# A change to a kernel

A Trainium2 kernel in raw Bass. Each change is traced through the code before it is run; then its result is given, and at the end why.

## The inputs

The reference program's inputs, by name, type and shape:

~~~text
x: float32 [8, 128, 512]
ctx_4096: float32 [8, 128, 512]
mask_BxSxS2_ff1: float32 [8, 128, 128]
g_xattn: float32 [2]
g_ffn: float32 [2]
L0_ffn_w_gate: float32 [1376, 512]
L0_ffn_w_up: float32 [1376, 512]
L0_ffn_w_down: float32 [512, 1376]
L1_xattn_wq: float32 [512, 4096]
L1_xattn_wk: float32 [512, 1024]
L1_xattn_wv: float32 [512, 1024]
L1_xattn_wo: float32 [4096, 512]
L1_ffn_W_base: float32 [512, 512]
L1_ffn_b_base: float32 [512]
L1_ffn_W_router: float32 [8, 512]
L1_ffn_b_router: float32 [8]
L1_ffn_lora_A: float32 [8, 512, 16]
L1_ffn_lora_B: float32 [8, 16, 512]
~~~

## The kernel

This version passes the check below. Parts that the changes do not touch are left out, as marked.

~~~python
from contextlib import ExitStack
import concourse.bass as bass
from concourse import mybir
from concourse.alu_op_type import AluOpType as ALU
ACT = mybir.ActivationFunctionType
F32 = mybir.dt.float32
F32R = mybir.dt.float32r
BF16 = mybir.dt.bfloat16
FP8 = mybir.dt.float8e4
I32 = mybir.dt.int32
AX_X = mybir.AxisListType.X
P = 128
B = 8
S = 128
T = B * S
D = 512
C = D // P
HQ, G, DH = 32, 8, 128
R = HQ // G
HALF = T // 2
# ... lines 21 to 24 left out
E, RANK = 8, 16
# ... lines 26 to 31 left out
def build(nc, x, ctx_in, mask, g_xattn, g_ffn, w_gate, w_up, w_down, wq, wk, wv, wo,
# ... lines 33 to 37 left out
    with root:
        def sem(name):
            return root.enter_context(nc.semaphore(name))
        def alloc(stack, name, shape, dt):
            return stack.enter_context(nc.sbuf_tensor(name, shape, dt))
        def bank(stack, name, shape, dt):
            return stack.enter_context(nc.psum_tensor(name, shape, dt))
        tab = alloc(root, "tab", [P, 3, P], F32)
        ident, cos_t, sin_t = tab[:, 0, :], tab[:, 1, :], tab[:, 2, :]
        ident16 = alloc(root, "ident16", [P, P], BF16)
        gates = alloc(root, "gates", [P, 4], F32)
        tg = alloc(root, "tg", [P, 4], F32)
        neg_half = alloc(root, "neg_half", [P, 1], F32)
        x_res = alloc(root, "x_res", [P, B, D], F32)
        mask_lim = alloc(root, "mask_lim", [P, B, S], F32)
        xT_hi = alloc(root, "xT_hi", [P, C, T], F32R)
        xT_lo = alloc(root, "xT_lo", [P, C, T], F32R)
# ... lines 55 to 58 left out
        xn = alloc(root, "xn", [P, D], F32)
# ... lines 60 to 63 left out
        s_dve = sem("s_dve")
        s_var, s_root, s_rstd, s_applied = sem("s_var"), sem("s_root"), sem("s_rstd"), sem("s_applied")
        def product3(pe, out_ap, lhs, rhs, start=True, stop=True):
            pe.matmul(out_ap, lhs[0], rhs[0], start=start, stop=False)
            pe.matmul(out_ap, lhs[0], rhs[1], start=False, stop=False)
            return pe.matmul(out_ap, lhs[1], rhs[0], start=False, stop=stop)
        def need(eng, s, value):
            if not isinstance(value, int) or value > 0:
                eng.wait_ge(s, value)
        dve_n = [0]
        def mark(ins):
            dve_n[0] += 1
            ins.then_inc(s_dve, 1)
            return dve_n[0]
        def link(dve, ins):
            dve.wait_ge(s_dve, mark(ins))
        def by_chunk(ap):
            return ap.rearrange("p (c s) -> p c s", c=C)
        ln_n = [0, 0, 0]
        ln_slot = [[0, 0], [0, 0]]
        def ln_stats(dve, src, slot=0):
            need(dve, s_rstd, ln_slot[0][slot])
            link(dve, dve.bn_stats(stats[:, slot, :], src))
            link(dve, dve.bn_aggr(mv[:, slot, :], stats[:, slot, :]))
            dve.tensor_scalar(ve[:, slot, 0:1], mv[:, slot, 1:2], EPS, None, ALU.add).then_inc(s_var, 1)
            dve.tensor_scalar(ve[:, slot, 1:2], mv[:, slot, 0:1], -1.0, None, ALU.mult).then_inc(s_var, 1)
            ln_n[0] += 1
            ln_slot[0][slot] = ln_n[0]
        def ln_root(pool, slot=0):
            need(pool, s_applied, ln_slot[1][slot])
            ln_n[1] += 1
            ln_slot[1][slot] = ln_n[1]
            pool.wait_ge(s_var, 2 * ln_n[1])
            pool.tensor_tensor(rn[:, slot, 0:1], ve[:, slot, 0:1], neg_half[:, :], ALU.pow).then_inc(s_root, 1)
            pool.wait_ge(s_root, ln_n[1])
            pool.tensor_tensor(rn[:, slot, 1:2], ve[:, slot, 1:2], rn[:, slot, 0:1], ALU.mult).then_inc(s_rstd, 1)
        def ln_apply(act, src, dst, slot=0):
            ln_n[2] += 1
            act.wait_ge(s_rstd, ln_n[2])
            act.activation(dst, src, ACT.Identity, bias=rn[:, slot, 1:2], scale=rn[:, slot, 0:1]).then_inc(s_applied, 1)
        with ExitStack() as mid:
            wguT = alloc(mid, "wguT", [P, 2, C, INTER], BF16)
            wdT = alloc(mid, "wdT", [P, IC, D], BF16)
            with ExitStack() as st:
# ... lines 108 to 132 left out
                bt = bank(st, "a_bt", [P, 512], F32)
# ... lines 134 to 147 left out
                blk = st.enter_context(nc.Block())
# ... lines 149 to 166 left out
                def _(sp):
# ... lines 168 to 222 left out
                def _(pool):
                    pool.memset(neg_half[:, :], -0.5).then_inc(s_const, 1)
                    pool.wait_ge(s_const, 1)
                    def to_units(t):
                        pool.wait_ge(s_wsc, t + 1)
                        need(pool, s_wq, t - 1)
                        pool.tensor_tensor(w_view(w_u[:, t % 2, :], t), w_view(w_raw[:, t % 3, :], t),
                                           scale_view(w_rs[:, t % 3, :], t), ALU.mult).then_inc(s_wu, 1)
                    to_units(0)
                    for t in range(STEPS):
                        if t < B:
                            ln_root(pool)
                        if t + 1 < NT:
                            to_units(t + 1)
                        u = t - KV0
                        if 0 <= u < UNITS:
                            pool.wait_ge(s_kswap, u + 1)
                            need(pool, s_krot, u)
                            pool.tensor_tensor(by_batch(k_t2), by_batch(k_swap), over_batches(sin_t), ALU.mult).then_inc(s_kt2, 1)
                            pool.wait_ge(s_kt2, u + 1)
                            pool.wait_ge(s_kt1, u + 1)
                            need(pool, s_kst, 16 * u)
                            pool.tensor_tensor(k_rot[:, :], k_t1[:, :], k_t2[:, :], ALU.add).then_inc(s_krot, 1)
                        if t < NT:
                            pool.wait_ge(s_wr, t + 1)
                            need(pool, s_wT, t - 1)
                            pool.tensor_tensor(w_view(w_q[:, t % 2, :], t), w_view(w_u[:, t % 2, :], t),
                                               scale_view(w_s[:, t % 3, :], t), ALU.mult).then_inc(s_wq, 1)
                @blk.scalar
                def _(act):
# ... lines 253 to 313 left out
                def _(dve):
# ... lines 315 to 320 left out
                    def split_ctx_lo(b):
                        dve.wait_ge(s_cthi, b + 1)
                        toks = slice(b * P, (b + 1) * P)
# ... lines 324 to 434 left out
                def _(pe):
                    pe.wait_ge(s_tab, 16)
                    for t in range(STEPS):
# ... lines 438 to 451 left out
                        if 0 <= u < UNITS:
# ... lines 453 to 457 left out
                            toks = slice((u8 % 2) * HALF, (u8 % 2 + 1) * HALF)
# ... lines 459 to 466 left out
                        if 0 <= u < UNITS:
                            pe.wait_ge(s_kvlo, 8 * c8 + 8)
                            need(pe, s_vev, u)
                            toks = slice(u8 * P, (u8 + 1) * P)
# ... lines 471 to 474 left out
                        if 0 <= b1 < B:
# ... lines 476 to 478 left out
                            toks = slice(b1 * P, (b1 + 1) * P)
# ... lines 480 to 499 left out
            with ExitStack() as st:
# ... lines 501 to 527 left out
                blk = st.enter_context(nc.Block())
# ... lines 529 to 537 left out
                def _(pool):
                    def input_units(b):
                        pool.wait_ge(s_xsc, b + 1)
                        need(pool, s_x8, b)
                        pool.tensor_tensor(to_blocks(x_w[:, :]), to_blocks(xn[:, :]), over_block(xs, 2, D), ALU.mult).then_inc(s_xw, 1)
                    def input_back(b):
                        pool.wait_ge(s_x8, b + 1)
                        need(pool, s_xqT, b)
                        pool.tensor_tensor(to_blocks(x_q[:, :]), to_blocks(x_8[:, :]), over_block(xs, 1, D), ALU.mult).then_inc(s_xq, 1)
                    def inner_units(b):
                        pool.wait_ge(s_isc, b + 1)
                        need(pool, s_i8, b)
                        pool.tensor_tensor(to_blocks(i_w[:, :]), to_blocks(inter[:, :]), over_block(is_, 2, INTER),
                                           ALU.mult).then_inc(s_iw, 1)
                    def inner_back(b):
                        pool.wait_ge(s_i8, b + 1)
                        need(pool, s_iqT, b)
                        pool.tensor_tensor(to_blocks(i_q[:, :]), to_blocks(i_8[:, :]), over_block(is_, 1, INTER),
                                           ALU.mult).then_inc(s_iq, 1)
                    ln_root(pool, 0)
                    input_units(0)
                    input_back(0)
                    for s in range(B + 1):
                        if s + 1 < B:
                            ln_root(pool, 0)
                        if s >= 1:
                            inner_back(s - 1)
                        if s + 1 < B:
                            input_units(s + 1)
                            input_back(s + 1)
                        if s < B:
                            inner_units(s)
                        if s >= 1:
                            ln_root(pool, 1)
                @blk.vector
                def _(dve):
# ... lines 574 to 578 left out
                    def input_max(b):
                        dve.wait_ge(s_applied, input_norms(b))
                        need(dve, s_xq, b)
                        return mark(dve.tensor_reduce(xs[:, 0, :], to_blocks(xn[:, :]), AX_X, ALU.max, apply_absolute_value=True))
                    def input_scale(a):
                        dve.wait_ge(s_dve, a)
# ... lines 585 to 590 left out
                    def gate_up(s, i):
# ... lines 592 to 595 left out
                        dve.tensor_tensor(inter[:, o:o + n], sil[:, q % 2, 0:n], gu[q % 2][1][:, 0:n], ALU.mult).then_inc(s_mul, 1)
# ... lines 597 to 604 left out
                    for s in range(B + 2):
# ... lines 606 to 624 left out
                        if s >= 2:
                            b = s - 2
                            dve.wait_ge(s_n2hi, b + 1)
                            toks = slice(b * P, (b + 1) * P)
                            dve.tensor_tensor(xT_lo[:, :, toks], by_chunk(bn2[:, :]), xT_hi[:, :, toks].bitcast(F32),
                                              ALU.subtract).then_inc(s_n2lo, 1)
                        if 1 <= s <= B:
                            b = s - 1
                            dve.wait_ge(s_dn, b + 1)
                            dve.scalar_tensor_tensor(x_res[:, b, :], bd[:, :], tg[:, 2:3], x_res[:, b, :],
                                                     ALU.mult, ALU.add).then_inc(s_res1, 1)
# ... lines 636 to 638 left out
                def _(act):
# ... lines 640 to 642 left out
                    def x_from_psum(b):
                        act.wait_ge(s_xqT, b + 1)
                        need(act, s_gu, 3 * b)
                        act.activation(x_qT[:, :, :], by_chunk(bxt), ACT.Copy).then_inc(s_xqTc, 1)
# ... lines 647 to 654 left out
                    for s in range(B + 2):
# ... lines 656 to 665 left out
                        if 1 <= s <= B:
# ... lines 667 to 669 left out
                            act.activation(i_qT[:, 0:8, :], bit[0][:, :].rearrange("p (c s) -> p c s", c=8), ACT.Copy)
                            act.activation(i_qT[:, 8:10, :], bit[1][:, 0:256].rearrange("p (c s) -> p c s", c=2), ACT.Copy)
                            act.activation(i_qT[0:ILAST, 10, :], bit[1][0:ILAST, 256:384], ACT.Copy).then_inc(s_iqTc, 1)
                        if s + 1 < B:
                            x_from_psum(s + 1)
                        if s >= 2:
                            b = s - 2
                            act.wait_ge(s_n2T, b + 1)
                            act.activation(xT_hi[:, :, b * P:(b + 1) * P], by_chunk(bn2[:, :]), ACT.Copy).then_inc(s_n2hi, 1)
                @blk.tensor
                def _(pe):
# ... lines 681 to 686 left out
                    for s in range(B + 2):
# ... lines 688 to 715 left out
                        if s >= 2:
                            b = s - 2
                            pe.wait_ge(s_applied, output_norms(b))
                            if b:
                                pe.wait_ge(s_n2lo, b)
                            for c in range(C):
                                last = pe.transpose(bn2[:, c * P:(c + 1) * P], xn2[:, c * P:(c + 1) * P], ident)
                            last.then_inc(s_n2T, 1)
        with ExitStack() as st:
            WIN = 16
            NWIN = G * B // WIN
# ... lines 727 to 731 left out
            wo_raw = alloc(st, "wo_raw", [P, 2, D], F32)
            wo_hi = alloc(st, "wo_hi", [P, 2, R, D], F32R)
            wo_lo = alloc(st, "wo_lo", [P, 2, R, D], F32R)
# ... lines 735 to 747 left out
            b_s = [bank(st, f"c_s{i}", [P, 512], F32) for i in range(2)]
            b_q = [bank(st, f"c_q{i}", [P, 512], F32) for i in range(2)]
            b_pt = bank(st, "c_pt", [P, 512], F32)
            b_ot = bank(st, "c_ot", [P, 512], F32)
            b_o = [bank(st, f"c_o{i}", [P, 512], F32) for i in range(2)]
            s_kv = [sem("s_kv0"), sem("s_kv1")]
            s_wqraw = [sem("s_wqraw0"), sem("s_wqraw1")]
            s_woraw = [sem("s_woraw0"), sem("s_woraw1")]
            s_wqhi, s_wqlo, s_wohi, s_wolo = (sem(n) for n in ("s_wqhi", "s_wqlo", "s_wohi", "s_wolo"))
# ... lines 757 to 762 stand in the diff
                return not (last and j > LAST)
# ... lines 764 to 770 stand in the diff
                b = j % 8
                more = not (last and j >= 8)
                return (8 * k + 4 * (j // 8 + 1), b - 1 if more and 1 <= b <= 4 else None,
                        b - 4 if more and b >= 4 else None, (j // 8 + 1) % 2)
            def run_steps(eng, step):
                step(0, 0, False)
                step(0, 1, False)
# ... lines 778 to 785 stand in the diff
                    sp.dma_start(wq_raw[:, slot, :, :],
                                 wq[:, bass.ds((g * R + h) * DH, DH)].rearrange("(c p) n -> p c n", p=P))\
                      .then_inc(s_wqraw[slot], 16)
# ... lines 789 to 800 left out
                        need(sp, s_wolo, w0 + h - 1)
                        load_wo(h % 2, g, h)
                query_weights(0, 0, 0)
# ... lines 804 to 812 stand in the diff
                        query_weights(g, w, 2)
                        sp.wait_ge(s_o, 16 * k + 8 * j + 1)
                        load_kv((1 + j) % 2, g)
                        if not last:
                            query_weights(g + 1, w + R, 0)
                        output_weights(g, w, 2)
                        if not last:
                            output_weights(g + 1, w + R, 0)
# ... lines 821 to 826 stand in the diff
                    pool.wait_ge(s_qswap, u + 1)
                    need(pool, s_qrot, u)
                    pool.tensor_tensor(q_t2[:, :].rearrange("p (b s) -> p b s", s=S),
                                       q_swap[:, :].rearrange("p (b s) -> p b s", s=S),
                                       sin_t.unsqueeze(1).broadcast_to([P, B // 2, S]), ALU.mult).then_inc(s_qt2, 1)
                def normalise(n):
                    pool.wait_ge(s_ri, n + 1)
                    need(pool, s_pT, n)
                    pool.tensor_tensor(pn[:, :, :], pr[:, :, :], rinv[:, :].unsqueeze(2).broadcast_to([P, R, S]),
                                       ALU.mult).then_inc(s_nrm, 1)
                def step(k, j, last):
                    n = WIN * k + j
                    if with_scores(j, last):
# ... lines 840 to 847 stand in the diff
                def wq_split(w, h):
                    act.wait_ge(s_wqraw[h % 2], 8 * w + 16 - 8 * (h % 2))
                    act.activation(wq_hi[:, h, :, :], wq_raw[:, h % 2, :, :], ACT.Copy).then_inc(s_wqhi, 1)
                def wo_split(w, h, par):
                    act.wait_ge(s_woraw[h % 2], 8 * w + 16 - 8 * (h % 2))
                    act.activation(wo_hi[:, par, h, :], wo_raw[:, h % 2, :], ACT.Copy).then_inc(s_wohi, 1)
                def swap(u, par):
                    act.wait_ge(s_qmm, u + 1)
                    need(act, s_qt2, u)
                    act.activation(q_swap[0:64, :], b_q[par][64:128, :], ACT.Copy)
                    act.activation(q_swap[64:128, :], b_q[par][0:64, :], ACT.Copy).then_inc(s_qswap, 1)
# ... lines 859 to 865 left out
                def back(m):
                    act.wait_ge(s_pT, m + 1)
                    act.activation(pT[:, :, :], by_chunk(b_pt[:, :]), ACT.Copy).then_inc(s_pTc, 1)
                def out_hi(m, par):
                    act.wait_ge(s_oT, m + 1)
# ... lines 871 to 876 stand in the diff
                        wq_split(w + wq_head, wq_head)
                    if wo_head is not None:
                        wo_split(w + wo_head, wo_head, par)
                    if with_output(j, last):
                        back(n - 1)
                    if with_scores(j, last):
# ... lines 883 to 888 stand in the diff
                    wq_split(h, h)
                for h in range(R):
# ... lines 891 to 897 stand in the diff
                    dve.wait_ge(s_wqhi, w + 1)
                    dve.tensor_tensor(wq_lo[:, h, :, :], wq_raw[:, h % 2, :, :], wq_hi[:, h, :, :].bitcast(F32),
                                      ALU.subtract).then_inc(s_wqlo, 1)
                def wo_split(w, h, par):
                    dve.wait_ge(s_wohi, w + 1)
                    dve.tensor_tensor(wo_lo[:, par, h, :], wo_raw[:, h % 2, :], wo_hi[:, par, h, :].bitcast(F32),
                                      ALU.subtract).then_inc(s_wolo, 1)
                def cos_part(u, par):
                    dve.wait_ge(s_qswap, u + 1)
                    need(dve, s_qrot, u)
                    dve.tensor_tensor(q_t1[:, :].rearrange("p (b s) -> p b s", s=S),
                                      b_q[par][:, :].rearrange("p (b s) -> p b s", s=S),
                                      cos_t.unsqueeze(1).broadcast_to([P, B // 2, S]), ALU.mult).then_inc(s_qt1, 1)
                def rotate(u, half, h):
                    dve.wait_ge(s_qt1, u + 1)
                    dve.wait_ge(s_qt2, u + 1)
                    dve.tensor_tensor(qT[:, half, h, :], q_t1[:, :], q_t2[:, :], ALU.add).then_inc(s_qrot, 1)
                def mask_and_max(n, par, b):
                    dve.wait_ge(s_sc, n + 1)
                    need(dve, s_ex, n)
                    dve.tensor_tensor(sc_m[:, :, :], by_chunk(b_s[par][:, :]),
                                      mask_lim[:, b, :].unsqueeze(1).broadcast_to([P, R, S]), ALU.min).then_inc(s_msk, 1)
                    dve.wait_ge(s_msk, n + 1)
                    dve.tensor_reduce(nmax[:, 0, :], sc_m[:, :, :], AX_X, ALU.max).then_inc(s_mx0, 1)
                    dve.wait_ge(s_mx0, n + 1)
                    dve.tensor_scalar(nmax[:, 1, :], nmax[:, 0, :], -L1_SCALE, None, ALU.mult).then_inc(s_mx, 1)
                def recip(n):
                    dve.wait_ge(s_ex, n + 1)
                    need(dve, s_nrm, n)
                    dve.reciprocal(rinv[:, :], rsum[:, :]).then_inc(s_ri, 1)
                def out_lo(m, par):
                    dve.wait_ge(s_ohi, m + 1)
                    dve.tensor_tensor(oT_lo[:, par, :, :], by_chunk(b_ot[:, :]), oT_hi[:, par, :, :].bitcast(F32),
                                      ALU.subtract).then_inc(s_olo, 1)
                def residual(m, par, b):
                    dve.wait_ge(s_o, m + 1)
                    dve.scalar_tensor_tensor(x_res[:, b, :], b_o[par][:, :], tg[:, 1:2], x_res[:, b, :],
                                             ALU.mult, ALU.add).then_inc(s_acc, 1)
                def step(k, j, last):
                    n = WIN * k + j
                    w, wq_head, wo_head, par = splits(k, j, last)
                    if wq_head is not None:
                        wq_split(w + wq_head, wq_head)
                    if wo_head is not None:
                        wo_split(w + wo_head, wo_head, par)
                    if with_scores(j, last):
                        mask_and_max(n, j % 2, j % 8)
# ... lines 945 to 957 stand in the diff
                    wo_split(h, h, 0)
# ... lines 959 to 965 stand in the diff
                    pe.wait_ge(s_qrot, q_ready)
                    pe.wait_ge(s_kv[g2], kv_ready)
                    for h in range(R):
                        last = pe.matmul(b_s[par][:, h * S:(h + 1) * S], qT[:, b // 4, h, (b % 4) * S:(b % 4 + 1) * S],
                                         kt_sb[:, g2, b * S:(b + 1) * S], start=True, stop=True)
                    last.then_inc(s_sc, 1)
                def queries(u, par, half, h, w):
                    pe.wait_ge(s_wqlo, w)
                    need(pe, s_qt1, u - 1)
                    toks = slice(half * HALF, (half + 1) * HALF)
                    for c in range(C):
                        last = product3(pe, b_q[par][:, :], (wq_hi[:, h, c, :], wq_lo[:, h, c, :]),
                                        (xT_hi[:, c, toks], xT_lo[:, c, toks]), c == 0, c == C - 1)
                    last.then_inc(s_qmm, 1)
                def transposes(m):
                    pe.wait_ge(s_nrm, m + 1)
                    for h in range(R):
                        last = pe.transpose(b_pt[:, h * S:(h + 1) * S], pn[:, h, :], ident)
                    last.then_inc(s_pT, 1)
                def weigh_v(m, g2, b):
                    pe.wait_ge(s_pTc, m + 1)
                    need(pe, s_olo, m)
                    pe.matmul(b_ot[:, :], v_sb[:, g2, b, :], pT[:, :, :], start=True, stop=True).then_inc(s_oT, 1)
                def project(m, par, g2, w):
                    pe.wait_ge(s_olo, m + 1)
                    pe.wait_ge(s_wolo, w)
                    pe.wait_ge(s_acc, m + 1)
                    for h in range(R):
                        last = product3(pe, b_o[par][:, :], (oT_hi[:, par, h, :], oT_lo[:, par, h, :]),
                                        (wo_hi[:, g2, h, :], wo_lo[:, g2, h, :]), h == 0, h == R - 1)
                    last.then_inc(s_o, 1)
                def step(k, j, last):
                    n = WIN * k + j
                    if with_scores(j, last):
                        scores(n, j % 2, j % 8, j // 8 % 2, 16 * k + 8 * (j // 8) + 4 * (j % 8 // 4) + 4,
# ... lines 1001 to 1006 stand in the diff
                    if with_output(j, last):
# ... lines 1008 to 1186 stand in the diff
def shape_table():
    import numpy as np
    inv = (1.0 / np.float32(10000.0) ** (np.arange(0, DH, 2, dtype=np.float32) / np.float32(DH))).astype(np.float32)
    ang = np.arange(S, dtype=np.float32)[:, None] * inv[None, :]
    cos, sin = np.cos(ang).T, np.sin(ang).T
    return np.concatenate([np.eye(P), np.concatenate([cos, cos]), np.concatenate([-sin, sin])], axis=1).astype(np.float32)
def kernel(**inputs):
# ... lines 1194 to 1205 left out
    args.append(nc.dram_tensor("out_0_dram", (B, S, D), F32, kind="ExternalOutput").ap())
# ... lines 1207 to 1209 left out
~~~

## The check

Each version is built for the chip and then run in the instruction-level simulator with its race detector on. The run must end, and the outputs must be finite and agree with the reference within bounds. A version can fail by a data race, a semaphore race, a deadlock, NaN or inf, wrong values, a read of memory that it has not written, or a refusal by the build. The simulator fills memory that was never written with NaN and refuses most reads of bytes that still belong to an earlier tile.

## Change 1, to the kernel above

~~~diff
--- before.py
+++ after.py
@@ -757,6 +757,36 @@
             s_qmm, s_qswap, s_qt1, s_qt2, s_qrot = (sem(n) for n in ("s_qmm", "s_qswap", "s_qt1", "s_qt2", "s_qrot"))
             s_sc, s_msk, s_mx0, s_mx, s_ex, s_ri, s_nrm = (sem(n) for n in ("s_sc", "s_msk", "s_mx0", "s_mx", "s_ex", "s_ri", "s_nrm"))
             s_pT, s_pTc, s_oT, s_ohi, s_olo, s_o, s_acc = (sem(n) for n in ("s_pT", "s_pTc", "s_oT", "s_ohi", "s_olo", "s_o", "s_acc"))
+            ER = E * RANK
+            NRT = E + ER
+            GRP = B // 2
+            wb_raw = alloc(st, "wb_raw", [P, C, D], F32)
+            wb_hi = alloc(st, "wb_hi", [P, C, D], F32R)
+            wb_lo = alloc(st, "wb_lo", [P, C, D], F32R)
+            wr_raw = alloc(st, "wr_raw", [E, D], F32)
+            ra = alloc(st, "ra", [P, C, NRT], F32)
+            ra_hi = alloc(st, "ra_hi", [P, C, NRT], F32R)
+            ra_lo = alloc(st, "ra_lo", [P, C, NRT], F32R)
+            lb = alloc(st, "lb", [P, D], F32)
+            bias_b = alloc(st, "bias_b", [P, D], F32)
+            bias_r = alloc(st, "bias_r", [P, E], F32)
+            kvec = alloc(st, "kvec", [P, GRP, E], F32)
+            going = alloc(st, "going", [P, GRP, E], F32)
+            z = alloc(st, "z", [P, 7, GRP, E], F32)
+            per_tok = alloc(st, "per_tok", [P, 4, GRP], F32)
+            hw = alloc(st, "hw", [P, GRP, E, RANK], F32)
+            hwT = alloc(st, "hwT", [P, GRP, P], F32)
+            b_lg = [b_s[0], b_s[1], b_pt, b_ot]
+            b_hw = [b_s[0], b_pt]
+            b_x, b_y = b_q[0], b_q[1]
+            s_dw, s_dr, s_da, s_db, s_dbias = (sem(n) for n in ("s_dw", "s_dr", "s_da", "s_db", "s_dbias"))
+            s_wbT, s_wbhi, s_wblo, s_rT, s_rTc, s_rahi, s_ralo = (
+                sem(n) for n in ("s_wbT", "s_wbhi", "s_wblo", "s_rT", "s_rTc", "s_rahi", "s_ralo"))
+            s_n3T, s_n3hi, s_n3lo, s_xb = (sem(n) for n in ("s_n3T", "s_n3hi", "s_n3lo", "s_xb"))
+            s_lg, s_hw, s_hT, s_hTc, s_base, s_y, s_lora, s_yo = (
+                sem(n) for n in ("s_lg", "s_hw", "s_hT", "s_hTc", "s_base", "s_y", "s_lora", "s_yo"))
+            s_out, s_kvec, s_gbias = sem("s_out"), sem("s_kvec"), sem("s_gbias")
+            NORMS = 3 * B
             blk = st.enter_context(nc.Block())
             LAST = WIN - 1
             def with_scores(j, last):
@@ -764,7 +794,7 @@
             def with_output(j, last):
                 return j >= 1 and not (last and j - 1 > LAST)
             def with_projection(j, last):
-                return j >= 2
+                return j >= 2 and not (last and j - 2 > LAST)
             def with_unit(j, last):
                 return not (last and j + 4 > LAST)
             def splits(k, j, last):
@@ -778,8 +808,13 @@
                 with eng.Fori(0, NWIN - 1) as k:
                     for j in range(2, WIN + 2):
                         step(k, j, False)
-                for j in range(2, WIN + 2):
+                for j in range(2, END):
                     step(NWIN - 1, j, True)
+            J_NORM, J_TRANS, J_BASE = 10, 11, 12
+            J_GROUP0, J_GROUP1 = WIN + 1, WIN + 3
+            END = J_BASE + B
+            def batch_at(j, last, first):
+                return j - first if last and 0 <= j - first < B else None
             @blk.sync
             def _(sp):
                 def load_wq(slot, g, h):
@@ -804,9 +839,17 @@
                 load_kv(0, 0)
                 output_weights(0, 0, 0)
                 query_weights(0, 0, 2)
+                sp.dma_start(wb_raw[:, :, :], W_base.rearrange("(o p) n -> p o n", p=P)).then_inc(s_dw, 16)
+                sp.dma_start(wr_raw[:, :], W_router).then_inc(s_dr, 16)
                 output_weights(0, 0, 2)
                 query_weights(1, R, 0)
                 output_weights(1, R, 0)
+                for e in range(E):
+                    sp.dma_start(ra[:, :, E + e * RANK:E + (e + 1) * RANK],
+                                 lora_A[e].rearrange("(c p) r -> p c r", p=P)).then_inc(s_da, 16)
+                sp.dma_start(lb[:, :], lora_B.rearrange("e r o -> (e r) o")).then_inc(s_db, 16)
+                sp.dma_start(bias_b[:, :], b_base.rearrange("(a n) -> a n", a=1).broadcast_to([P, D])).then_inc(s_dbias, 16)
+                sp.dma_start(bias_r[:, :], b_router.rearrange("(a n) -> a n", a=1).broadcast_to([P, E])).then_inc(s_dbias, 16)
                 def window(k, last):
                     for j in range(1 if last else 2):
                         g, w = 2 * k + 1 + j, 8 * k + R * (1 + j)
@@ -821,6 +864,10 @@
                 with sp.Fori(0, NWIN - 1) as k:
                     window(k, False)
                 window(NWIN - 1, True)
+                for b in range(B):
+                    sp.wait_ge(s_yo, b + 1)
+                    sp.dma_start(out[b], x_res[:, b, :]).then_inc(s_out, 16)
+                sp.wait_ge(s_out, 16 * B)
             @blk.gpsimd
             def _(pool):
                 def sin_part(u):
@@ -840,8 +887,21 @@
                         normalise(n)
                     if with_unit(j, last):
                         sin_part(n + 4)
+                    b = batch_at(j, last, J_TRANS)
+                    if b is not None:
+                        pool.wait_ge(s_applied, NORMS + b + 1)
+                        pool.tensor_tensor(x_res[:, b, :], x_res[:, b, :], bias_b[:, :], ALU.add).then_inc(s_xb, 1)
+                    if batch_at(j, last, J_NORM) is not None:
+                        ln_root(pool)
                 for u in range(4):
                     sin_part(u)
+                for e in range(E):
+                    pool.memset(kvec[:, :, e], float(e + 1))
+                pool.memset(going[:, :, 0], 0.0)
+                pool.memset(going[:, :, 1:E], 1.0).then_inc(s_kvec, 1)
+                pool.wait_ge(s_dbias, 32)
+                pool.tensor_tensor(bias_b[:, :], bias_b[:, :], tg[:, 3:4].broadcast_to([P, D]), ALU.mult).then_inc(s_gbias, 1)
+                pool.wait_ge(s_gbias, 1)
                 run_steps(pool, step)
             @blk.scalar
             def _(act):
@@ -871,6 +931,10 @@
                     act.activation(oT_hi[:, par, :, :], by_chunk(b_ot[:, :]), ACT.Copy).then_inc(s_ohi, 1)
                 def step(k, j, last):
                     n = WIN * k + j
+                    b = batch_at(j, last, J_TRANS)
+                    if b is not None:
+                        need(act, s_n3T, b)
+                        ln_apply(act, x_res[:, b, :], xn[:, :])
                     w, wq_head, wo_head, par = splits(k, j, last)
                     if wq_head is not None:
                         act.wait_ge(s_qmm, 8 * (2 * k + j // 8) + 4 + wq_head + 1)
@@ -883,6 +947,9 @@
                         exps(n)
                     if with_unit(j, last):
                         swap(n + 4, j % 2)
+                    if b is not None:
+                        act.wait_ge(s_n3T, b + 1)
+                        act.activation(xT_hi[:, :, b * P:(b + 1) * P], by_chunk(b_x[:, :]), ACT.Copy).then_inc(s_n3hi, 1)
                     if with_output(j, last):
                         out_hi(n - 1, (j - 1) % 2)
                 for h in range(R):
@@ -891,7 +958,19 @@
                     wo_split(h, h, 0)
                 for u in range(4):
                     swap(u, u % 2)
+                act.wait_ge(s_rT, 1)
+                act.activation(ra[:, :, 0:E], b_ot[:, 0:C * E].rearrange("p (c e) -> p c e", c=C), ACT.Copy).then_inc(s_rTc, 1)
+                for c in range(C):
+                    act.wait_ge(s_wbT, c + 1)
+                    act.activation(wb_hi[:, c, :], b_o[c % 2][:, :], ACT.Copy).then_inc(s_wbhi, 1)
+                act.wait_ge(s_rTc, 1)
+                act.wait_ge(s_da, 16 * E)
+                act.activation(ra_hi[:, :, :], ra[:, :, :], ACT.Copy).then_inc(s_rahi, 1)
                 run_steps(act, step)
+                for g in range(2):
+                    act.wait_ge(s_hT, g + 1)
+                    need(act, s_lora, GRP * g)
+                    act.activation(hwT[:, :, :], by_chunk(b_hw[g][:, :]), ACT.Copy).then_inc(s_hTc, 1)
             @blk.vector
             def _(dve):
                 def wq_split(w, h):
@@ -945,13 +1024,82 @@
                         recip(n)
                     if with_unit(j, last):
                         cos_part(n + 4, j % 2)
+                    b = batch_at(j, last, J_TRANS)
+                    if b is not None and j < WIN + 1:
+                        input_lo(b)
                     if with_output(j, last):
                         out_lo(n - 1, (j - 1) % 2)
                     if with_unit(j, last):
                         rotate(n + 4, (j + 4) % 8 // 4, (j + 4) % 4)
                     if with_projection(j, last):
                         residual(n - 2, j % 2, (j - 2) % 8)
-                dve.drain().then_inc(s_acc, 2)
+                    if batch_at(j, last, J_NORM) is not None:
+                        ln_stats(dve, x_res[:, j - J_NORM, :])
+                    if b is not None and j >= WIN + 1:
+                        input_lo(b)
+                    if last and j == J_GROUP0:
+                        sparsemax(0)
+                    if last and j == J_GROUP1:
+                        sparsemax(1)
+                    if batch_at(j, last, J_BASE) is not None:
+                        base(j - J_BASE)
+                def input_lo(b):
+                    dve.wait_ge(s_n3hi, b + 1)
+                    toks = slice(b * P, (b + 1) * P)
+                    dve.tensor_tensor(xT_lo[:, :, toks], by_chunk(b_x[:, :]), xT_hi[:, :, toks].bitcast(F32),
+                                      ALU.subtract).then_inc(s_n3lo, 1)
+                def base(b):
+                    dve.wait_ge(s_base, b + 1)
+                    dve.wait_ge(s_xb, b + 1)
+                    dve.scalar_tensor_tensor(x_res[:, b, :], b_y[:, :], tg[:, 3:4], x_res[:, b, :], ALU.mult, ALU.add).then_inc(s_y, 1)
+                def lora(b):
+                    dve.wait_ge(s_lora, b + 1)
+                    dve.wait_ge(s_y, b + 1)
+                    dve.scalar_tensor_tensor(x_res[:, b, :], b_o[b % 2][:, :], tg[:, 3:4], x_res[:, b, :],
+                                             ALU.mult, ALU.add).then_inc(s_yo, 1)
+                def sparsemax(g):
+                    zl, zs, zc, kz, sup, on, w = (z[:, i] for i in range(7))
+                    count, total, inv, tau = (per_tok[:, i, :] for i in range(4))
+                    def flat(ap):
+                        return ap.rearrange("p b e -> p (b e)")
+                    def over_experts(ap):
+                        return ap.unsqueeze(2).broadcast_to([P, GRP, E])
+                    dve.wait_ge(s_lg, g + 1)
+                    for i in range(2):
+                        lg = b_lg[2 * g + i][:, 0:2 * NRT].rearrange("p (b n) -> p b n", b=2)
+                        a = mark(dve.tensor_tensor(zl[:, 2 * i:2 * i + 2, :], lg[:, :, 0:E],
+                                                   bias_r[:, :].unsqueeze(1).broadcast_to([P, 2, E]), ALU.add))
+                    dve.wait_ge(s_dve, a)
+                    for b in range(GRP):
+                        a = mark(dve.max(zs[:, b, :], zl[:, b, :]))
+                    dve.wait_ge(s_dve, a)
+                    mark(dve.tensor_tensor_scan(flat(zc), flat(going[:, :, :]), flat(zs), 0.0, ALU.mult, ALU.add))
+                    link(dve, dve.tensor_tensor(kz, zs, kvec[:, :, :], ALU.mult))
+                    link(dve, dve.scalar_tensor_tensor(flat(sup), flat(kz), 1.0, flat(zc), ALU.add, ALU.is_gt))
+                    link(dve, dve.tensor_reduce(count, sup, AX_X, ALU.add))
+                    mark(dve.reciprocal(inv, count))
+                    link(dve, dve.tensor_tensor(on, kvec[:, :, :], over_experts(count), ALU.is_equal))
+                    link(dve, dve.tensor_tensor(on, on, zc, ALU.mult))
+                    link(dve, dve.tensor_reduce(total, on, AX_X, ALU.add))
+                    link(dve, dve.scalar_tensor_tensor(tau, total, 1.0, inv, ALU.subtract, ALU.mult))
+                    link(dve, dve.tensor_tensor(w, zl, over_experts(tau), ALU.subtract))
+                    link(dve, dve.tensor_scalar(w, w, 0.0, None, ALU.max))
+                    need(dve, s_hT, g)
+                    for i in range(2):
+                        lg = b_lg[2 * g + i][:, 0:2 * NRT].rearrange("p (b n) -> p b n", b=2)
+                        for b in range(2):
+                            dve.tensor_tensor(hw[:, 2 * i + b, :, :], lg[:, b, E:NRT].rearrange("p (e r) -> p e r", e=E),
+                                              w[:, 2 * i + b, :].unsqueeze(2).broadcast_to([P, E, RANK]),
+                                              ALU.mult).then_inc(s_hw, 1)
+                def last_weights():
+                    for c in range(C):
+                        dve.wait_ge(s_wbhi, c + 1)
+                        dve.tensor_tensor(wb_lo[:, c, :], b_o[c % 2][:, :], wb_hi[:, c, :].bitcast(F32),
+                                          ALU.subtract).then_inc(s_wblo, 1)
+                    dve.drain().then_inc(s_acc, 2)
+                    dve.wait_ge(s_rahi, 1)
+                    dve.tensor_tensor(ra_lo[:, :, :], ra[:, :, :], ra_hi[:, :, :].bitcast(F32), ALU.subtract).then_inc(s_ralo, 1)
+                    dve.wait_ge(s_kvec, 1)
                 for h in range(R):
                     wq_split(h, h)
                 for h in range(R):
@@ -959,7 +1107,10 @@
                 for u in range(4):
                     cos_part(u, u % 2)
                     rotate(u, 0, u)
+                last_weights()
                 run_steps(dve, step)
+                for b in range(B):
+                    lora(b)
             @blk.tensor
             def _(pe):
                 def scores(n, par, b, g2, q_ready, kv_ready):
@@ -1001,6 +1152,11 @@
                                32 * (k + j // 8 // 2 + 1))
                     if with_output(j, last):
                         transposes(n - 1)
+                    bt, bb = batch_at(j, last, J_TRANS), batch_at(j, last, J_BASE)
+                    if bt is not None and j <= WIN:
+                        transpose_input(bt)
+                    if bb is not None and j <= WIN:
+                        base(bb)
                     if with_unit(j, last):
                         i = j + 4
                         queries(n + 4, j % 2, i % 8 // 4, i % 4, 8 * k + 4 * (i // 8) + i % 4 + 1)
@@ -1008,179 +1164,75 @@
                         weigh_v(n - 1, (j - 1) // 8 % 2, (j - 1) % 8)
                     if with_projection(j, last):
                         project(n - 2, j % 2, (j - 2) // 8 % 2, 8 * k + 4 * ((j - 2) // 8) + 4)
+                    if bt is not None and j > WIN:
+                        transpose_input(bt)
+                    if last and j == J_GROUP0:
+                        logits(0)
+                    if last and j == J_GROUP1:
+                        logits(1)
+                    if bb is not None and j > WIN:
+                        base(bb)
+                    if last and j == J_GROUP0 + 1:
+                        transpose_weighted(0)
+                def transpose_input(b):
+                    pe.wait_ge(s_applied, NORMS + b + 1)
+                    pe.wait_ge(s_qt1, 63)
+                    need(pe, s_n3lo, b)
+                    for c in range(C):
+                        last = pe.transpose(b_x[:, c * P:(c + 1) * P], xn[:, c * P:(c + 1) * P], ident)
+                    last.then_inc(s_n3T, 1)
+                def base(b):
+                    pe.wait_ge(s_n3lo, b + 1)
+                    pe.wait_ge(s_wblo, C)
+                    pe.wait_ge(s_qt1, 64)
+                    need(pe, s_y, b)
+                    toks = slice(b * P, (b + 1) * P)
+                    for c in range(C):
+                        last = product3(pe, b_y[:, :], (xT_hi[:, c, toks], xT_lo[:, c, toks]),
+                                        (wb_hi[:, c, :], wb_lo[:, c, :]), c == 0, c == C - 1)
+                    last.then_inc(s_base, 1)
+                def logits(g):
+                    pe.wait_ge(s_ralo, 1)
+                    pe.wait_ge(s_olo, G * B)
+                    for i in range(GRP):
+                        b = GRP * g + i
+                        pe.wait_ge(s_n3lo, b + 1)
+                        toks = slice(b * P, (b + 1) * P)
+                        for c in range(C):
+                            last = product3(pe, b_lg[b // 2][:, b % 2 * NRT:(b % 2 + 1) * NRT],
+                                            (xT_hi[:, c, toks], xT_lo[:, c, toks]),
+                                            (ra_hi[:, c, :], ra_lo[:, c, :]), c == 0, c == C - 1)
+                    last.then_inc(s_lg, 1)
+                def transpose_weighted(g):
+                    pe.wait_ge(s_hw, GRP * (g + 1))
+                    for i in range(GRP):
+                        last = pe.transpose(b_hw[g][:, i * P:(i + 1) * P], hw[:, i, :, :], ident)
+                    last.then_inc(s_hT, 1)
+                def lora(b):
+                    pe.wait_ge(s_hTc, b // GRP + 1)
+                    pe.wait_ge(s_db, 16)
+                    pe.wait_ge(s_acc, G * B + 2)
+                    need(pe, s_yo, b - 1)
+                    pe.matmul(b_o[b % 2][:, :], hwT[:, b % GRP, :], lb[:, :], start=True, stop=True).then_inc(s_lora, 1)
                 for u in range(4):
                     queries(u, u % 2, 0, u, u + 1)
-                run_steps(pe, step)
-        with ExitStack() as st:
-            ER = E * RANK
-            NRT = E + ER
-            wb_raw = alloc(st, "wb_raw", [P, C, D], F32)
-            wb_hi = alloc(st, "wb_hi", [P, C, D], F32R)
-            wb_lo = alloc(st, "wb_lo", [P, C, D], F32R)
-            wr_raw = alloc(st, "wr_raw", [E, D], F32)
-            ra = alloc(st, "ra", [P, C, NRT], F32)
-            ra_hi = alloc(st, "ra_hi", [P, C, NRT], F32R)
-            ra_lo = alloc(st, "ra_lo", [P, C, NRT], F32R)
-            lb = alloc(st, "lb", [P, D], F32)
-            bias_b = alloc(st, "bias_b", [P, D], F32)
-            bias_r = alloc(st, "bias_r", [P, E], F32)
-            kvec = alloc(st, "kvec", [P, E], F32)
-            one8 = alloc(st, "one8", [P, E], F32)
-            lg = alloc(st, "lg", [P, NRT], F32)
-            z = alloc(st, "z", [P, 8, E], F32)
-            sc1 = alloc(st, "sc1", [P, 4], F32)
-            hw = alloc(st, "hw", [P, E, RANK], F32)
-            hwT = alloc(st, "hwT", [P, P], F32)
-            tmp = alloc(st, "tmp", [P, D], F32)
-            y = alloc(st, "y", [P, 2, D], F32)
-            b_w = bank(st, "d_w", [P, 512], F32)
-            b_x = bank(st, "d_x", [P, 512], F32)
-            b_r = bank(st, "d_r", [P, 512], F32)
-            b_h = bank(st, "d_h", [P, 512], F32)
-            b_y = [bank(st, f"d_y{i}", [P, 512], F32) for i in range(2)]
-            s_dw, s_dr, s_da, s_db, s_dbias = (sem(n) for n in ("s_dw", "s_dr", "s_da", "s_db", "s_dbias"))
-            s_wbT, s_wbhi, s_wblo, s_rT, s_rTc, s_rahi, s_ralo = (sem(n) for n in ("s_wbT", "s_wbhi", "s_wblo", "s_rT", "s_rTc", "s_rahi", "s_ralo"))
-            s_n3T, s_n3hi, s_n3lo = (sem(n) for n in ("s_n3T", "s_n3hi", "s_n3lo"))
-            s_lg, s_hw, s_hT, s_hTc, s_y, s_yo = (sem(n) for n in ("s_lg", "s_hw", "s_hT", "s_hTc", "s_y", "s_yo"))
-            s_out = [sem("s_out0"), sem("s_out1")]
-            s_kv8 = sem("s_kv8")
-            blk = st.enter_context(nc.Block())
-            @blk.sync
-            def _(sp):
-                sp.dma_start(wb_raw[:, :, :], W_base.rearrange("(o p) n -> p o n", p=P)).then_inc(s_dw, 16)
-                sp.dma_start(wr_raw[:, :], W_router).then_inc(s_dr, 16)
-                for e in range(E):
-                    sp.dma_start(ra[:, :, E + e * RANK:E + (e + 1) * RANK],
-                                 lora_A[e].rearrange("(c p) r -> p c r", p=P)).then_inc(s_da, 16)
-                sp.dma_start(lb[:, :], lora_B.rearrange("e r o -> (e r) o")).then_inc(s_db, 16)
-                sp.dma_start(bias_b[:, :], b_base.rearrange("(a n) -> a n", a=1).broadcast_to([P, D])).then_inc(s_dbias, 16)
-                sp.dma_start(bias_r[:, :], b_router.rearrange("(a n) -> a n", a=1).broadcast_to([P, E])).then_inc(s_dbias, 16)
-                for b in range(B):
-                    sp.wait_ge(s_yo, b + 1)
-                    sp.dma_start(out[b], y[:, b % 2, :]).then_inc(s_out[b % 2], 16)
-                for o in s_out:
-                    sp.wait_ge(o, 16 * B // 2)
-            @blk.gpsimd
-            def _(pool):
-                pool.memset(one8[:, :], 1.0)
-                for e in range(E):
-                    last = pool.memset(kvec[:, e:e + 1], float(e + 1))
-                last.then_inc(s_kv8, 1)
-                for _i in range(B):
-                    ln_root(pool)
-            @blk.tensor
-            def _(pe):
                 pe.wait_ge(s_dr, 16)
                 for c in range(C):
-                    last = pe.transpose(b_r[:, c * E:(c + 1) * E], wr_raw[:, c * P:(c + 1) * P], ident[0:E, 0:E])
+                    last = pe.transpose(b_ot[:, c * E:(c + 1) * E], wr_raw[:, c * P:(c + 1) * P], ident[0:E, 0:E])
                 last.then_inc(s_rT, 1)
                 pe.wait_ge(s_dw, 16)
                 for c in range(C):
-                    if c:
-                        pe.wait_ge(s_wblo, c)
+                    need(pe, s_wblo, c - 1)
                     for o in range(C):
-                        last = pe.transpose(b_w[:, o * P:(o + 1) * P], wb_raw[:, o, c * P:(c + 1) * P], ident)
+                        last = pe.transpose(b_o[c % 2][:, o * P:(o + 1) * P], wb_raw[:, o, c * P:(c + 1) * P], ident)
                     last.then_inc(s_wbT, 1)
-                for s in range(B + 1):
-                    if s < B:
-                        pe.wait_ge(s_applied, 3 * B + s + 1)
-                        if s:
-                            pe.wait_ge(s_n3lo, s)
-                        for c in range(C):
-                            last = pe.transpose(b_x[:, c * P:(c + 1) * P], xn[:, c * P:(c + 1) * P], ident)
-                        last.then_inc(s_n3T, 1)
-                        pe.wait_ge(s_n3lo, s + 1)
-                        pe.wait_ge(s_ralo, 1)
-                        if s:
-                            pe.wait_ge(s_hw, s)
-                        else:
-                            pe.wait_ge(s_rTc, 1)
-                        toks = slice(s * P, (s + 1) * P)
-                        for c in range(C):
-                            last = product3(pe, b_r[:, 0:NRT], (xT_hi[:, c, toks], xT_lo[:, c, toks]),
-                                            (ra_hi[:, c, :], ra_lo[:, c, :]), c == 0, c == C - 1)
-                        last.then_inc(s_lg, 1)
-                    if s < B:
-                        pe.wait_ge(s_wblo, C)
-                        if s >= 2:
-                            pe.wait_ge(s_yo, s - 1)
-                        for c in range(C):
-                            product3(pe, b_y[s % 2][:, :], (xT_hi[:, c, toks], xT_lo[:, c, toks]),
-                                     (wb_hi[:, c, :], wb_lo[:, c, :]), c == 0, False)
-                    if s >= 1:
-                        b = s - 1
-                        pe.wait_ge(s_hw, b + 1)
-                        if b:
-                            pe.wait_ge(s_hTc, b)
-                        pe.transpose(b_h[:, 0:P], hw[:, :, :], ident).then_inc(s_hT, 1)
-                        pe.wait_ge(s_hTc, b + 1)
-                        pe.wait_ge(s_db, 16)
-                        pe.matmul(b_y[b % 2][:, :], hwT[:, :], lb[:, :], start=False, stop=True).then_inc(s_y, 1)
-            @blk.scalar
-            def _(act):
-                act.wait_ge(s_rT, 1)
-                act.activation(ra[:, :, 0:E], b_r[:, 0:C * E].rearrange("p (c e) -> p c e", c=C), ACT.Copy).then_inc(s_rTc, 1)
-                act.wait_ge(s_rTc, 1)
-                act.wait_ge(s_da, 16 * E)
-                act.activation(ra_hi[:, :, :], ra[:, :, :], ACT.Copy).then_inc(s_rahi, 1)
-                for c in range(C):
-                    act.wait_ge(s_wbT, c + 1)
-                    act.activation(wb_hi[:, c, :], b_w[:, :], ACT.Copy).then_inc(s_wbhi, 1)
-                for s in range(B + 1):
-                    if s < B:
-                        need(act, s_n3T, s)
-                        ln_apply(act, x_res[:, s, :], xn[:, :])
-                        act.wait_ge(s_n3T, s + 1)
-                        act.activation(xT_hi[:, :, s * P:(s + 1) * P], b_x[:, :].rearrange("p (c s) -> p c s", c=C),
-                                       ACT.Copy).then_inc(s_n3hi, 1)
-                    if s >= 1:
-                        b = s - 1
-                        act.wait_ge(s_hT, b + 1)
-                        if b:
-                            act.wait_ge(s_y, b)
-                        act.activation(hwT[:, :], b_h[:, 0:P], ACT.Copy).then_inc(s_hTc, 1)
-            @blk.vector
-            def _(dve):
-                dve.wait_ge(s_rahi, 1)
-                dve.tensor_tensor(ra_lo[:, :, :], ra[:, :, :], ra_hi[:, :, :].bitcast(F32), ALU.subtract).then_inc(s_ralo, 1)
-                for c in range(C):
-                    dve.wait_ge(s_wbhi, c + 1)
-                    dve.tensor_tensor(wb_lo[:, c, :], b_w[:, :], wb_hi[:, c, :].bitcast(F32), ALU.subtract).then_inc(s_wblo, 1)
-                dve.wait_ge(s_kv8, 1)
-                dve.wait_ge(s_dbias, 32)
-                for s in range(B + 1):
-                    if s < B:
-                        ln_stats(dve, x_res[:, s, :])
-                        dve.wait_ge(s_n3hi, s + 1)
-                        toks = slice(s * P, (s + 1) * P)
-                        dve.tensor_tensor(xT_lo[:, :, toks], b_x[:, :].rearrange("p (c s) -> p c s", c=C),
-                                          xT_hi[:, :, toks].bitcast(F32), ALU.subtract).then_inc(s_n3lo, 1)
-                    if s >= 1:
-                        b = s - 1
-                        dve.wait_ge(s_y, b + 1)
-                        link(dve, dve.tensor_tensor(tmp[:, :], b_y[b % 2][:, :], bias_b[:, :], ALU.add))
-                        if b >= 2:
-                            dve.wait_ge(s_out[b % 2], 16 * (b // 2))
-                        dve.scalar_tensor_tensor(y[:, b % 2, :], tmp[:, :], tg[:, 3:4], x_res[:, b, :],
-                                                 ALU.mult, ALU.add).then_inc(s_yo, 1)
-                    if s < B:
-                        dve.wait_ge(s_lg, s + 1)
-                        zl, zs, zc, kz, sup, on = (z[:, i, :] for i in range(6))
-                        link(dve, dve.tensor_tensor(zl, b_r[:, 0:E], bias_r[:, :], ALU.add))
-                        link(dve, dve.max(zs, zl))
-                        link(dve, dve.tensor_tensor_scan(zc, one8[:, :], zs, 0.0, ALU.mult, ALU.add))
-                        link(dve, dve.tensor_tensor(kz, zs, kvec[:, :], ALU.mult))
-                        link(dve, dve.scalar_tensor_tensor(sup, kz, 1.0, zc, ALU.add, ALU.is_gt))
-                        link(dve, dve.tensor_reduce(sc1[:, 0:1], sup, AX_X, ALU.add))
-                        link(dve, dve.scalar_tensor_tensor(on, kvec[:, :], sc1[:, 0:1], zc, ALU.is_equal, ALU.mult))
-                        link(dve, dve.tensor_reduce(sc1[:, 1:2], on, AX_X, ALU.add))
-                        link(dve, dve.reciprocal(sc1[:, 2:3], sc1[:, 0:1]))
-                        link(dve, dve.tensor_scalar(sc1[:, 3:4], sc1[:, 1:2], 1.0, sc1[:, 2:3], ALU.subtract, ALU.mult))
-                        link(dve, dve.tensor_scalar(z[:, 7, :], zl, sc1[:, 3:4], 0.0, ALU.subtract, ALU.max))
-                        if s:
-                            dve.wait_ge(s_hT, s)
-                        dve.tensor_tensor(hw[:, :, :], b_r[:, E:NRT].rearrange("p (e r) -> p e r", e=E),
-                                          z[:, 7, :].unsqueeze(2).broadcast_to([P, E, RANK]), ALU.mult).then_inc(s_hw, 1)
+                pe.wait_ge(s_rTc, 1)
+                run_steps(pe, step)
+                for b in range(GRP):
+                    lora(b)
+                transpose_weighted(1)
+                for b in range(GRP, B):
+                    lora(b)
 _INS = ['x', 'ctx_4096', 'mask_BxSxS2_ff1', 'g_xattn', 'g_ffn', 'L0_ffn_w_gate', 'L0_ffn_w_up', 'L0_ffn_w_down',
         'L1_xattn_wq', 'L1_xattn_wk', 'L1_xattn_wv', 'L1_xattn_wo', 'L1_ffn_W_base', 'L1_ffn_b_base',
         'L1_ffn_W_router', 'L1_ffn_b_router', 'L1_ffn_lora_A', 'L1_ffn_lora_B']
~~~

### Trace

1. The diff in order.
- New SBUF tensors `wb_raw` through `hwT` now live beside the attention phase's. PSUM aliases: `b_lg` = b_s[0], b_s[1], b_pt, b_ot; `b_hw` = b_s[0], b_pt; `b_x`, `b_y` = b_q[0], b_q[1]. New semaphores, and NORMS = 24.
- `with_projection` is bounded in the last window. `run_steps` ends at END = 12 + 8 = 20.
- sync: weight loads move early; outputs leave from `x_res`, on `s_out`.
- gpsimd: bias add into `x_res`, `ln_root` at J_NORM, kvec/going/bias_b setup.
- scalar: `ln_apply`, `xT_hi` copy, weight splits, hwT copies.
- vector: the `s_acc` drain moves into `last_weights`; `ln_stats`, `input_lo`, `sparsemax`, `base`, `lora` are added.
- tensor: transposes, base, logits, lora. The last block is removed.

2. Loop bounds, last window (k = 3, n = 48 + j). Scores run to j = 15, output to j = 16, projection to j = 17, units to j = 11 (unit 63). `splits` gives no heads for j >= 8, so j = 18 and 19 touch none. `batch_at` is None whenever `last` is False, so the python counters `ln_n` and `dve_n` do not advance inside `Fori`. The names after `run_steps` are bound before it is called.

3. Space, per partition. Printed root tensors: tab 1536, ident16 256, gates, tg and neg_half 36, x_res 16384, mask_lim 4096, xT 32768, xn 2048, in all 57124. New: wb 24576, wr_raw 2048, ra 6528, lb and bias_b 4096, bias_r 32, kvec and going 256, z 896, per_tok 64, hw and hwT 4096, in all 42592. Attention sizes inferred from use where the allocation is unprinted: wo 36864, wq 20480, K and V 16384, qT 16384, q_swap/t1/t2 6144, sc_m/pr/pn/pT 8192, oT 8192, in all 112640. The sum is 212356 against about 212992 (208 KiB). Small tensors and unseen root lines decide this, so it stays a risk and not a finding.

4. Startup banks. Do the `wb` transposes into b_o clash with the first `project`? `need(pe, s_wblo, c - 1)` guards each bank's reuse. `project(0)` waits `s_acc >= 1`, and the only early increment is `dve.drain().then_inc(s_acc, 2)`, after all four `wb_lo` reads. The Trainium skill's PSUM page says that a drain waits for the engine to go idle, so its increment covers those reads. b_ot is released by `pe.wait_ge(s_rTc, 1)`.

5. Can startup deadlock? `act` waits `s_da` for 128. On sync, the preceding `output_weights(1, R, 0)` needs `s_wolo` 3 and then 4, which DVE's initial four splits supply before `last_weights`. `pool` waits `s_dbias` 32, issued without further waits. No cycle appears in the printed lines.

6. Aliased b_q. `transpose_input(0)` at j = 11 writes b_q[0]. Its last unit is 62, read by `cos_part(62)`, and `s_qt1 >= 63` covers it; the scalar swap precedes through `s_qswap`. `base(0)` at j = 12 writes b_q[1] after `s_qt1 >= 64`. Later trips wait `s_n3lo` b and `s_y` b. Batch 0's xT columns are overwritten only after `s_n3T`, behind every earlier query matmul in PE order; unit 63 reads the second half.

7. Middle-trip liveness, j = 11. PE: transposes(58), `transpose_input(0)`, `queries(63)`. Scalar applied norm 0 at the start of the step, with `s_rstd` from pool j = 10. Scalar swaps unit 63 and then copies `xT_hi`; DVE does `cos_part(63)`, `input_lo(0)`, `out_lo(58)`. The orders match.

8. Tail. At j = 17 PE does project(63), transpose_input(6), logits(0), base(5). `s_olo >= 64` frees the score and output banks. DVE does residual(63), ln_stats(7), input_lo(6), sparsemax(0), base(5). At j = 18 `transpose_weighted(0)` needs `s_hw` 4, exactly four increments. At j = 19 logits(1) and sparsemax(1) follow, and its `hw` rewrite has `need(dve, s_hT, 1)`. `lora(b)` waits `s_acc` 66 = 64 + 2. hwT's rewrite waits `s_lora` 4. These counts agree.

9. Sparsemax operands. `going` zeroes the scan at each batch's first expert. `zc` is written by a merely marked scan, but the following link waits for a later DVE count before `zc` is read; `inv` is covered likewise. bias_r's DMA precedes through `s_dbias`, `s_gbias`, `s_xb`. Each instruction has at most one PSUM input. In-place `on` and `w` follow links.

10. The `x_res` chain, front end. For b = 0, j = 10:
`residual(n - 2, j % 2, (j - 2) % 8)`, i.e. residual(56, 0, 0), writes `x_res[:, 0, :]` and increments `s_acc` to 59.
Directly after it, `ln_stats(dve, x_res[:, j - J_NORM, :])` reads `x_res[:, 0, :]`.
What orders these two? `ln_stats` begins with `need(dve, s_rstd, ln_slot[0][slot])`, which names an earlier norm finished by the gpsimd engine and met independently of this residual. Then comes `bn_stats(stats[:, slot, :], src)`. The `link` wait comes after `bn_stats`, not before it. DVE never waits on `s_acc` anywhere in the printed lines.

11. Is queue order enough? The Trainium skill's Vector engine page says that the DRAIN does not make a same-engine read-after-write safe; with no semaphore between two consecutive DVE operations the tail of the written tile was read stale. No other DVE instruction stands between residual and `bn_stats`. The same pair recurs for j = 11 to 17, with only b changing (residuals 57 to 63). At j = 11, `need` asks for the norm of batch 0, again unrelated to residual(57). In the version before, `ln_stats` on these bytes stood in a separate block entered after the attention block; merging the blocks removed that boundary. Other close pairs carry waits: `mask_and_max` waits `s_msk`, and `lora` waits `s_y`.

12. The rest of the `x_res` chain. Pool's bias add waits `s_applied` 24 + b + 1, DVE `base` waits `s_xb`, `lora` waits `s_y`, and the output DMA waits `s_yo`. Ordered throughout.

13. Weighing. The unordered write and read of `x_res[:, b, :]` on DVE occurs in the last window on every schedule, as no semaphore links them. A space refusal would come earlier, but the sum falls just under the limit and rests on unseen sizes. No deadlock or count error was found. The forecast is a data race reported at the first J_NORM step, residual(56) against the first new `bn_stats`.

Verdict before the run: it fails with a data race (chance of passing: 12 in 100).

### Result

The version failed with a data race.

~~~text
RaceCondition: Single-core race (core 0)
READ(x_res) without proper synchronization with prior op WRITE(x_res) which is DVE instruction #987, but this READ is only synchronized with DVE instructions through #984.
Prior Instruction I-5455 : DVE TensorScalarPtr wait:S[s_o]>=57 out=[dt.float32@x_res_set:[[4096, 128], [1, 512]]] in=[dt.float32@c_o0_set:[[512, 128], [1, 512]], dt.float32@tg_set+1:[[4, 128], [1, 1]], dt.float32@x_res_set:[[4096, 128], [1, 512]]] op0=AluOpType.mult reverse0=False op1=AluOpType.add reverse1=False apply_transpose=False is_tensor_scalar_addr=False is_scalar_tensor_tensor=True is_tensor_tensor_scan=False negate_second_output=False  update:S[s_acc]++1
Current Instruction I-5457 : DVE BNStats wait:S[s_rstd]>=21 out=[dt.float32@stats_set:[[12, 128], [1, 6]]] in=[dt.float32@x_res_set:[[4096, 128], [1, 512]]]  update:S[s_dve]++1
~~~

## Trying a fix

Steps 10 and 11 found this fault. Instruction #987, waiting `s_o` >= 57, is `residual(56)`; the BNStats waiting `s_rstd` >= 21 is batch 0's. A wait on `s_acc` must stand before `bn_stats`: 2 + 57 = 59 at j = 10, generally `n + 1`, for all eight norms.

~~~diff
--- before.py
+++ after.py
@@ -1035,4 +1035,5 @@
                         residual(n - 2, j % 2, (j - 2) % 8)
                     if batch_at(j, last, J_NORM) is not None:
+                        dve.wait_ge(s_acc, n + 1)
                         ln_stats(dve, x_res[:, j - J_NORM, :])
                     if b is not None and j >= WIN + 1:
~~~

`residual(n - 2)` brings `s_acc` to n + 1, including the drain's 2, so each wait for 59 to 66 names exactly the preceding residual. No later increment can occur before the wait, as DVE makes them all. Each of j = 10 to 17 has a residual, so no new deadlock follows. Scalar and gpsimd accesses inherit the order through `s_var` and `s_rstd`. The main risk is a second fault hidden in the tail or sparsemax. Chance of passing: 84 in 100.

The patched version passed the check.

The run confirms that the missing order before `bn_stats` was the only fault the check finds, with the build's space limit and the tail's counts also accepted; the patched version was not run on a chip. The patch cures the fault. It orders only each norm's statistics after the residual just before them, and every part of the change stays. The printed lines show no other place to mend.

## Why change 1 failed

DVE's queue order starts a later instruction after an earlier one, but does not guarantee that the earlier write is complete before the later read; the Trainium skill's Vector engine page says that AWS's compiler treats such a pair as needing a semaphore. Before the change, a block boundary stood between these residuals and the norms.

Harm on a chip is not settled. The page measured stale reads for a `[P,1]` scalar operand and for the tail of a tile just written; here the whole row is read from its head.

The trace in hindsight. Steps 10 and 11 decided the case and hold. Recounted, they agree with the code: residual(63) brings `s_acc` to 2 + 64 = 66, the value that the tensor engine's `lora` waits for, and the pairs run from j = 10 to j = 17.

Step 3 rested on inferred attention sizes and unseen root lines, though its sum of 57124 + 42592 + 112640 = 212356 is right. The build accepted the kernel, which closes that doubt. Step 5 rested partly on left-out sync lines. The patched version's pass supports the counts and orders of steps 4 to 9 and 12 in the simulator.

To carry over. When blocks are merged so that a DVE read of a tile follows the DVE write of it with no block boundary between them, check that an explicit drain stands between them, or that a wait before the read counts an increment that comes only once the write is complete, such as one on the write itself, on a later DVE compute instruction or on a drain after it. A wait on an older event, or one placed after the read, does not order the pair.
